# A change to a kernel

A Trainium2 kernel in raw Bass. Each change is traced through the code before it is run; then its result is given, and at the end why.

## The inputs

The reference program's inputs, by name, type and shape:

~~~text
L0_attn_x: float32 [2, 1024, 128]
L0_attn_W_attn: float32 [128, 384]
L0_attn_b_attn: float32 [384]
L0_attn_W_proj: float32 [128, 128]
L0_attn_b_proj: float32 [128]
L0_ffn_Wqkv: float32 [6, 128, 3072]
L0_ffn_q_scale: float32 [6, 64]
L0_ffn_k_scale: float32 [6, 64]
L0_ffn_Wo: float32 [6, 1024, 128]
L0_ffn_ln_g: float32 [6, 128]
L0_ffn_ln_b: float32 [6, 128]
L0_ffn_W1: float32 [6, 128, 682]
L0_ffn_b1: float32 [6, 682]
L0_ffn_W2: float32 [6, 341, 128]
L0_ffn_b2: float32 [6, 128]
~~~

## The kernel

This version passes the check below. Parts that the changes do not touch are left out, as marked.

~~~python
import concourse.bass as bass
from concourse import mybir
from contextlib import ExitStack
B, N, C, P = 2, 1024, 128, 128
TILES = B * N // P
PER_SEQ = N // P
DEPTH, HEADS, WIN = 6, 16, 32
D = 64
DA = C // HEADS
INNER = HEADS * D
FF = int(C * 4 * 2 / 3)
# ... lines 12 to 17 stand in the diff
PER_ROW = ROWS // DA
SUPER = 4
SUPERS = TILES // SUPER
HB = 8 * D
PAR = 9
# ... lines 23 to 29 stand in the diff
    with ctx:
        def sb(name, shape, dt=f32):
            return ctx.enter_context(nc.sbuf_tensor(name, shape, dt))
        def sem(name):
            return ctx.enter_context(nc.semaphore(name))
        x_nat = sb("x_nat", [P, TILES, C])
        nat2 = sb("nat2", [P, 2, TILES, C])
        y_nat, ln_nat = nat2[:, 0], nat2[:, 1]
# ... lines 38 to 47 left out
        ropeL = sb("ropeL", [P, 4, TILES, D])
        idf = sb("idf", [P, P])
        idb = sb("idb", [P, P], mybir.dt.uint16)
        sel = sb("sel", [P, PER_ROW])
# ... lines 52 to 57 stand in the diff
        def first_only(columns):
            at[0] += columns
            return vspace[:, at[0] - columns:at[0]]
        wa = first_only(3 * C)
# ... lines 62 to 70 stand in the diff
        shared = sb("shared", [P, 2 * HEADS * KEYS])
        wqkv0 = shared[:, 0:3 * INNER]
        kEach = shared[:, 3 * INNER:3 * INNER + 2 * PER_ROW * KEYS].rearrange("p (a h k) -> p a h k", a=2, h=PER_ROW)
        follows = sb("follows", [P, TILES])
# ... lines 75 to 85 left out
        kT = sb("kT", [P, 2, 8, KEYS])
        v_nat = sb("v_nat", [P, 2, INNER])
        nmax = sb("nmax", [P, 2, HEADS])
# ... lines 89 to 95 stand in the diff
        xf = shared[:, used:used + 2 * SUPER * P].rearrange("p (a t q) -> p a t q", a=2, t=SUPER)
        used += 2 * SUPER * P
        xn = sb("xn", [P, SUPER, C])
# ... lines 99 to 103 left out
        veps = sb("veps", [P, TILES])
        rstd = sb("rstd", [P, TILES])
        bank = [ctx.enter_context(nc.psum_tensor(f"bank{i}", [P, 512], f32)) for i in range(8)]
# ... lines 107 to 113 stand in the diff
        scl_loaded, qkv_loaded, wo_loaded = sem("scl_loaded"), sem("qkv_loaded"), sem("wo_loaded")
        ffn_loaded = sem("ffn_loaded")
        edge = sem("edge")
        init_done = sem("init_done")
        rope_ready = sem("rope_ready")
        w_split, w_rest = sem("w_split"), sem("w_rest")
        n_eps, n_pow, n_norm, n_step = sem("n_eps"), sem("n_pow"), sem("n_norm"), sem("n_step")
        lnT_full, lnT_free = sem("lnT_full"), sem("lnT_free")
        a_bias, a_xs, a_pj = sem("a_bias"), sem("a_xs"), sem("a_pj")
        a_q, a_k, a_v, a_prev, a_keys = sem("a_q"), sem("a_k"), sem("a_v"), sem("a_prev"), sem("a_keys")
# ... lines 124 to 129 stand in the diff
        pj_ready, pj_act, pj_dve = sem("pj_ready"), sem("pj_act"), sem("pj_dve")
        n2_ready, n2c_ready = sem("n2_ready"), sem("n2c_ready")
        pool_step, w_ready = sem("pool_step"), sem("w_ready")
# ... lines 133 to 138 stand in the diff
        ot_full, ot_evac = sem("ot_full"), sem("ot_evac")
        wo_done, y_free = sem("wo_done"), sem("y_free")
        f_x, f_t1, f_st, f_eps, f_pow, f_xn, f_t2, f_xnT = (sem(n) for n in (
            "f_x", "f_t1", "f_st", "f_eps", "f_pow", "f_xn", "f_t2", "f_xnT"))
# ... lines 143 to 149 stand in the diff
        def begin(eng, k):
            at_least(eng, phase, 4 * k)
        def end(eng):
# ... lines 153 to 166 left out
                layer(l, False)
            layer(DEPTH - 1, True)
        def seen(t, p):
# ... lines 170 to 175 stand in the diff
            for s in range(SUPERS):
                eng.dma_start(x_nat[:, s * SUPER:(s + 1) * SUPER, :],
# ... lines 178 to 194 stand in the diff
                eng.dma_start(vw[WIN:SPAN, p, 0, :], v_nat[0:HALF, p, :]).then_inc(v_seen[p], 16)
                eng.dma_start(vw[:, p, 1, :], v_nat[WIN:P, p, :]).then_inc(v_seen[p], 16)
                if not last:
                    at_least(eng, pv_done, t * 2)
                    eng.dma_start(vw[0:WIN, 1 - p, 0, :], v_nat[P - WIN:P, p, :]).then_inc(v_prev[1 - p], 16)
            for l in range(DEPTH):
                t0 = l * TILES
                if l == 0:
                    eng.dma_start(scl[:, :, :], scales[l, :, :, :]).then_inc(scl_loaded, 16)
                    eng.dma_start(wqkv0, Wqkv[l, :, :]).then_inc(qkv_loaded, 16)
                    eng.dma_start(wo[:, :, :], Wo[l, :, :].rearrange("(i p) c -> p i c", p=P)).then_inc(wo_loaded, 16)
                    eng.dma_start(w1[:, :], W1[l, :, :]).then_inc(ffn_loaded, 16)
                    eng.dma_start(w2[:, :, :], W2[l, :, :].rearrange("(i p) c -> p i c", p=P)).then_inc(ffn_loaded, 16)
                    eng.dma_start(vec[:, :], par[l, :, :]).then_inc(ffn_loaded, 16)
# ... lines 209 to 217 left out
                if l < DEPTH - 1:
                    eng.wait_ge(rope_ready, 4 * (l + 1))
                    eng.dma_start(scl[:, :, :], scales[l + 1, :, :, :]).then_inc(scl_loaded, 16)
                    eng.wait_ge(w_rest, 3 * (l + 1))
                    eng.dma_start(wqkv, Wqkv[l + 1, :, :]).then_inc(qkv_loaded, 16)
# ... lines 223 to 228 left out
                if l < DEPTH - 1:
                    eng.wait_ge(wo_done, 2 * TILES * (l + 1))
                    eng.dma_start(wo[:, :, :], Wo[l + 1, :, :].rearrange("(i p) c -> p i c", p=P)).then_inc(wo_loaded, 16)
                    eng.wait_ge(f_out, SUPERS * (l + 1))
                    eng.dma_start(w1[:, :], W1[l + 1, :, :]).then_inc(ffn_loaded, 16)
                    eng.dma_start(w2[:, :, :], W2[l + 1, :, :].rearrange("(i p) c -> p i c", p=P)).then_inc(ffn_loaded, 16)
                    eng.dma_start(vec[:, :], par[l + 1, :, :]).then_inc(ffn_loaded, 16)
# ... lines 236 to 240 left out
        @block.gpsimd
        def _(eng):
            def pow_norm(k, g):
                eng.wait_ge(n_eps, k * SUPERS + g + 1)
                nc.gpsimd.tensor_tensor(rstd[:, g * SUPER:(g + 1) * SUPER], veps[:, g * SUPER:(g + 1) * SUPER],
# ... lines 246 to 252 stand in the diff
            pow_norm(0, 0)
            pow_norm(0, 1)
            nc.gpsimd.memset(kT[:, :, :, :], 0.0).then_inc(init_done, 1)
            pow_norm(0, 2)
            pow_norm(0, 3)
            nc.gpsimd.memset(xB[:, :, :], 0.0).then_inc(init_done, 1)
            nc.gpsimd.memset(w_nat[:, :, :], 0.0).then_inc(init_done, 1)
            nc.gpsimd.memset(n2[:, :, :, :], 1e-24).then_inc(init_done, 1)
            eng.wait_ge(init_done, 9)
            def rotate(q_idx):
                for j in range(4):
# ... lines 264 to 267 left out
                    nc.gpsimd.tensor_tensor(tsum[:, r, :], tc_[:, r, :], ts_[:, r, :], ALU.add).then_inc(pool_step, 1)
                    eng.wait_ge(pool_step, Q * 2 + 2)
                    at_least(eng, tp_full, Q - 1)
                    nc.gpsimd.tensor_tensor(
                        w_nat[:, r, :].rearrange("p (h d) -> p h d", d=D), tsum[:, r, :].rearrange("p (h d) -> p h d", d=D),
                        rn[:, r, :].rearrange("p (h o) -> p h o", o=1).to_broadcast([P, 8, D]), ALU.mult).then_inc(w_ready, 1)
            end(eng)
            begin(eng, 1)
            def split_keys(t, p):
                if isinstance(t, int) and t == 0:
                    eng.wait_ge(c_loaded, CONSTS)
# ... lines 279 to 281 left out
                nc.gpsimd.tensor_tensor(
                    kEach[:, p, :, :], kT[:, p, 0, :].rearrange("p (o k) -> p o k", o=1).to_broadcast([P, PER_ROW, KEYS]),
                    sel[:, :].rearrange("p (h o) -> p h o", o=1).to_broadcast([P, PER_ROW, KEYS]),
# ... lines 285 to 288 left out
            def table(l, k):
                eng.wait_ge(scl_loaded, (l + 1) * 16)
                nc.gpsimd.tensor_tensor(
                    ropeL[:, k, :, :].rearrange("p (b t) d -> p b (t d)", b=B),
                    rope0[:, k, :, :].rearrange("p (o t) d -> p o (t d)", o=1).to_broadcast([P, B, PER_SEQ * D]),
                    scl[:, k, :].rearrange("p (o d) -> p o d", o=1).to_broadcast([P, TILES, D]),
                    ALU.mult).then_inc(rope_ready, 1)
            def rest(l, k, first=False):
                eng.wait_ge(w_split, l * 3 + k + 1)
                cols = slice(k * INNER, (k + 1) * INNER)
                nc.gpsimd.tensor_tensor(w_lo[:, cols], (wqkv0 if first else wqkv)[:, cols], w_hi[:, cols].bitcast(f32),
# ... lines 300 to 312 left out
            nc.gpsimd.memset(vw[0:WIN, 0, 0, :], 0.0).then_inc(init_done, 1)
            eng.wait_ge(init_done, 10)
# ... lines 315 to 336 left out
        @block.scalar
        def _(eng):
            def lnT(k):
                for s in range(SUPERS):
# ... lines 341 to 343 left out
                    tl = slice(s * SUPER, (s + 1) * SUPER)
# ... lines 345 to 356 left out
            def split(l, k, first=False):
# ... lines 358 to 360 left out
                cols = slice(k * INNER, (k + 1) * INNER)
                nc.scalar.activation(w_hi[:, cols], (wqkv0 if first else wqkv)[:, cols], ACT.Copy).then_inc(w_split, 1)
            def shifted(l, s):
                lo, tl = C // 2, slice(s * SUPER, (s + 1) * SUPER)
# ... lines 365 to 370 left out
            def qkv_first(t, p):
                eng.wait_ge(a_pj, t + 1)
                at_least(eng, a_s, t * 2 - 2)
                nc.scalar.activation(qT[:, p, 0, :], QKV[:, 0:P], ACT.Identity, scale=DA ** -0.5, bias=bias_q[:, 0:1]
                                     ).then_inc(a_q, 1)
                at_least(eng, a_keys, t - 1)
# ... lines 377 to 398 stand in the diff
                for i in range(4):
                    head = 8 * G + 2 * i + b
                    last = nc.scalar.activation(
                        prob[:, 4 * b + i, :], SB[b][:, i * SPAN:(i + 1) * SPAN], ACT.Exp,
                        bias=nmax[:, p, 8 * G + 4 * b + i:8 * G + 4 * b + i + 1], accum_out=lsum[:, p, head:head + 1])
                last.then_inc(p_ready, 1)
            def probs_out(t, G, b, at):
                eng.wait_ge(pt_full, t * 4 + (2 * G + b + 1))
                at_least(eng, pv_done, t * 2 + G)
                nc.scalar.activation(pT[:, 4 * b:4 * b + 4, :], RING[at][0:SPAN, :].rearrange("p (h q) -> p h q", h=4),
# ... lines 409 to 414 left out
            def values(t, p, j):
                eng.wait_ge(pj_ready, t * 6 + (V_AT[j] + 1))
                at_least(eng, v_seen[p], seen(t, p) - 32)
                at_least(eng, v_prev[1 - p], t * 8 - (0 if p == 0 else 8))
                nc.scalar.activation(v_nat[:, p, j * HB:(j + 1) * HB], PJ[V_AT[j] % 2][:, :], ACT.Copy).then_inc(pj_act, 1)
            def heads_out_T(t, G, at):
                eng.wait_ge(ot_full, t * 2 + (G + 1))
                at_least(eng, wo_done, t * 2 + (G - 1))
                nc.scalar.activation(oT[:, G, :], RING[at][:, :], ACT.Copy).then_inc(ot_evac, 1)
            def heads_T(t, p, j, at):
                eng.wait_ge(tp_full, t * 4 + (j + 1))
                at_least(eng, s_ready, t * 2 - 2)
                src = RING[at][:, :].rearrange("p (g q) -> p g q", g=4)
                g0 = 4 * (j // 2)
                dst = qT[:, p, g0:g0 + 4, :] if j % 2 == 0 else kT[:, p, g0:g0 + 4, WIN:KEYS]
                nc.scalar.activation(dst, src, ACT.Copy).then_inc(tp_free, 1)
            eng.wait_ge(init_done, 9)
# ... lines 432 to 435 left out
            copy_first(1, 1)
            eng.wait_ge(a_bias, 1)
            qkv_first(0, 0)
# ... lines 439 to 447 stand in the diff
                    qkv_first(t + 2, p)
                    copy_first(n + 3, 1 - p)
                if isinstance(n, int) and n in (0, 1, TILES - 2):
                    split(0, min(n, 2), True)
                if not opening:
# ... lines 453 to 458 stand in the diff
            lnT(1)
            end(eng)
            begin(eng, 3)
# ... lines 462 to 476 left out
            def layer(l, last):
                t0 = l * TILES
                def tile(t, n, p, opening, closing):
                    if closing:
                        shifted(l, 0)
                        shifted(l, 1)
                    exps(t, p, 0, 0)
                    if not closing:
                        square(t + 1, 0)
                    heads_T(t, p, 2, 6 if opening else 4)
                    if not opening:
                        heads_out_T(t - 1, 1, 6)
                    exps(t, p, 0, 1)
                    if not closing:
                        square(t + 1, 1)
                    heads_T(t, p, 3, 4)
                    if not closing and not (isinstance(n, int) and n == TILES - 2):
                        copy_input(n + 2, p)
                    probs_out(t, 0, 0, 6)
                    if not closing:
                        square(t + 1, 2)
                    probs_out(t, 0, 1, 4)
                    exps(t, p, 1, 0)
                    exps(t, p, 1, 1)
                    if closing:
                        normed_T(0)
                    else:
                        values(t + 1, 1 - p, 0)
                        heads_T(t + 1, 1 - p, 0, 6)
                    probs_out(t, 1, 0, 4)
                    if closing:
                        normed_T(1)
                    else:
                        square(t + 1, 3)
                        values(t + 1, 1 - p, 1)
                        heads_T(t + 1, 1 - p, 1, 6)
                    probs_out(t, 1, 1, 6)
                    heads_out_T(t, 0, 4)
                def normed_T(s):
# ... lines 516 to 521 left out
                    nc.scalar.activation(xnT[:, s % 2, :], T2[:, :], ACT.Identity, scale=vec[:, 0:1],
                                         bias=vec[:, 1:2]).then_inc(f_xnT, 1)
                def gate(s, i):
# ... lines 525 to 529 left out
                    nc.scalar.activation(gl[0:m, r, :], GATE[r][0:m, :], ACT.Gelu,
                                         bias=vec[0:m, 5 + i:6 + i]).then_inc(f_act, 1)
# ... lines 532 to 562 left out
            for s in range(SUPERS):
                eng.wait_ge(lnT_full, 2 * SUPERS + s + 1)
                nc.scalar.activation(y_nat[:, s * SUPER:(s + 1) * SUPER, :],
                                     bank[s][:, :].rearrange("p (t q) -> p t q", t=SUPER), ACT.Copy
                                     ).then_inc(lnT_free, 1)
        @block.vector
        def _(eng):
# ... lines 570 to 577 left out
            def deviations(g):
# ... lines 579 to 581 left out
                gl4 = slice(g * SUPER, (g + 1) * SUPER)
                nc.vector.tensor_scalar(veps[:, gl4], mv[:, gl4, 1], EPS, None, ALU.add).then_inc(n_eps, 1)
# ... lines 584 to 588 left out
                return last
            steps = [0]
            def maxima_first(t, p, G):
# ... lines 592 to 604 stand in the diff
                eng.wait_ge(a_linv, t + 1)
                at_least(eng, a_ot_full, t)
                nc.vector.tensor_tensor(
                    o_nat[:, 0, 0:C].rearrange("p (h d) -> p h d", d=DA), OB[:, 0:C].rearrange("p (h d) -> p h d", d=DA),
                    linv[:, p, :].rearrange("p (h o) -> p h o", o=1).to_broadcast([P, HEADS, DA]),
# ... lines 610 to 616 stand in the diff
                nc.vector.tensor_scalar(kT[:, p, 0, 0:WIN], kT[:, 1 - p, 0, P:KEYS], follows[:, bass.ds(n, 1)], None,
                                        ALU.mult).then_inc(a_prev, 1)
            def maxima(t, p, G):
                for b in range(2):
                    eng.wait_ge(s_ready, t * 2 + (G + 1))
                    nc.vector.tensor_reduce(nmax[:, p, 8 * G + 4 * b:8 * G + 4 * b + 4],
                                            SB[b][:, 0:4 * SPAN].rearrange("p (h k) -> p h k", h=4),
                                            AX.X, ALU.max, negate=True).then_inc(max_ready, 1)
            def heads_out(t, p, G):
                eng.wait_ge(pv_done, t * 2 + (G + 1))
                hs = slice(8 * G, 8 * G + 8)
                nc.vector.reciprocal(linv[:, p, hs], lsum[:, p, hs]).then_inc(linv_ready, 1)
                eng.wait_ge(linv_ready, t * 2 + (G + 1))
                nc.vector.tensor_tensor(
                    o_nat[:, G, :].rearrange("p (h d) -> p h d", d=D), OB[:, :].rearrange("p (h d) -> p h d", d=D),
                    linv[:, p, hs].rearrange("p (h o) -> p h o", o=1).to_broadcast([P, 8, D]),
                    ALU.mult).then_inc(o_evac, 1)
            def residual(t, n):
                eng.wait_ge(wo_done, t * 2 + 2)
                nc.vector.tensor_tensor(xB[:, n + 1, 0:1], YB[:, P - 1:P], xA[:, n, P:P + 1], ALU.add)
                nc.vector.tensor_tensor(xB[:, n, 1:P + 1], YB[:, 0:P], xA[:, n, 1:P + 1], ALU.add
                                        ).then_inc(y_free, 1)
            def copy_prev(t, n, p):
                at_least(eng, tp_free, t * 4)
                at_least(eng, s_ready, t * 2 - 2)
                nc.vector.tensor_scalar(kT[:, p, :, 0:WIN], kT[:, 1 - p, :, P:KEYS], follows[:, bass.ds(n, 1)], None,
                                        ALU.mult).then_inc(prev_ready, 1)
            def input_rest(t, n, p):
                eng.wait_ge(xs_ready, t * 2 + 2)
                for a, rows in ((1, slice(0, C // 2)), (0, slice(C // 2, C))):
                    nc.vector.tensor_tensor(xs_lo[rows, p, :], xA[rows, n, a:P + a], xs[rows, p, :].bitcast(f32),
                                            ALU.subtract).then_inc(xs_rest, 1)
            def rotary(t, n, j, fresh=False):
# ... lines 650 to 654 left out
                nc.vector.tensor_reduce(n2[:, r, :, 0], sq[:, r, :].rearrange(heads3, d=D), AX.X, ALU.add
                                        ).then_inc(n2_ready, 1)
                k = 2 * (j % 2)
                nc.vector.tensor_tensor(
                    tc_[:, r, :].rearrange(heads3, d=D), pj[:, :].rearrange(heads3, d=D),
                    ropeL[:, k, n, :].rearrange("p (o d) -> p o d", o=1).to_broadcast([P, 8, D]), ALU.mult)
                eng.wait_ge(n2_ready, Q + 1)
                nc.vector.tensor_reduce(n2c[:, r, :], n2[:, r, :, :], AX.X, ALU.max).then_inc(n2c_ready, 1)
                for a in range(2):
                    lo, hi = a * (D // 2), (1 - a) * (D // 2)
                    last = nc.vector.tensor_tensor(
                        ts_[:, r, :].rearrange(heads3, d=D)[:, :, lo:lo + D // 2],
                        pj[:, :].rearrange(heads3, d=D)[:, :, hi:hi + D // 2],
                        ropeL[:, k + 1, n, lo:lo + D // 2].rearrange("p (o d) -> p o d", o=1
                                                                     ).to_broadcast([P, 8, D // 2]), ALU.mult)
# ... lines 670 to 679 left out
            eng.wait_ge(c_loaded, CONSTS)
            nc.vector.tensor_scalar(bias_q[:, :], bias_c[:, 0:1], DA ** -0.5, None, ALU.mult).then_inc(a_bias, 1)
            copy_prev_first(0, 0, 0)
            copy_prev_first(1, 1, 1)
            maxima_first(0, 0, 0)
# ... lines 685 to 707 stand in the diff
                eng.wait_ge(a_y, t + 1)
                settle(nc.vector.bn_stats(stats[:, n, :], y_nat[:, n, :]))
            tiles(eng, tile_first, close, 0)
            end(eng)
            def add_up(g):
                g4 = slice(g * SUPER, (g + 1) * SUPER)
                settle(normalise(y_nat, 1, g))
                settle(nc.vector.tensor_tensor(x_nat[:, g4, :], x_nat[:, g4, :], ln_nat[:, g4, :], ALU.add))
# ... lines 716 to 742 left out
            def final_moments(g):
                eng.wait_ge(lnT_free, g + 1)
                moments(y_nat, g)
                deviations(g)
            def layer(l, last):
                t0 = l * TILES
                def norm_stats(s):
# ... lines 750 to 758 left out
                    nc.vector.tensor_scalar(veps[:, 0:SUPER], mv[:, 0:SUPER, 1], EPS, None, ALU.add).then_inc(f_eps, 1)
# ... lines 760 to 768 left out
                def hidden(s, i):
# ... lines 770 to 773 left out
                    nc.vector.scalar_tensor_tensor(hid[0:m, s % 2, i, :], UP[r][0:m, :], vec[0:m, 2 + i:3 + i],
                                                   gl[0:m, r, :], ALU.add, ALU.mult).then_inc(f_hid, 1)
                def output(s):
# ... lines 777 to 781 left out
                    nc.vector.scalar_tensor_tensor(xA[:, t4, 1:P + 1], y4, vec[:, 8:9], xB[:, t4, 1:P + 1],
                                                   ALU.add, ALU.add).then_inc(f_out, 1)
                def tile(t, n, p, opening, closing):
                    maxima(t, p, 0)
                    if closing:
                        norm_stats(0)
                    if not opening:
                        heads_out(t - 1, 1 - p, 1)
                        if not (isinstance(n, int) and n == 1):
                            residual(t - 2, n - 2)
                    if closing:
                        norm(0)
                        norm_stats(1)
                    else:
                        rotary(t + 1, n + 1, 0)
                        rotary(t + 1, n + 1, 1)
                    maxima(t, p, 1)
                    if closing:
                        norm(1)
                    else:
                        rotary(t + 1, n + 1, 2)
                    heads_out(t, p, 0)
                    if not closing:
                        copy_prev(t + 1, n + 1, 1 - p)
                        if not (isinstance(n, int) and n == TILES - 2):
                            input_rest(t + 2, n + 2, p)
                        rotary(t + 1, n + 1, 3)
# ... lines 809 to 848 left out
            def final_sum(g):
                g4 = slice(g * SUPER, (g + 1) * SUPER)
                settle(normalise(y_nat, 3, g))
                nc.vector.tensor_tensor(x_nat[:, g4, :], x_nat[:, g4, :], ln_nat[:, g4, :], ALU.add).then_inc(out_ready, 1)
# ... lines 853 to 857 left out
        @block.tensor
        def _(eng):
            def transposes(src, g):
                for j in range(SUPER):
                    last = nc.tensor.transpose(bank[g][:, j * P:(j + 1) * P], src(g * SUPER + j), idf[:, :])
# ... lines 863 to 869 left out
                transposes(lambda n: xA[:, n, 1:P + 1], g)
            def scores_first(t, n, p, G):
                eng.wait_ge(a_q, t + 1)
# ... lines 873 to 908 stand in the diff
                for k in range(2):
                    nc.tensor.matmul(QKV[:, k * P:(k + 1) * P], wa[:, k * C:(k + 1) * C], xs0[:, p, :], start=True, stop=True)
                nc.tensor.matmul(QKV[:, 2 * P:3 * P], xs0[:, p, :], wa[:, 2 * C:3 * C], start=True, stop=True
# ... lines 912 to 956 stand in the diff
                eng.wait_ge(prev_ready, t + 1)
                at_least(eng, p_ready, t * 4 + 2 * G)
                for b in range(2):
                    nc.tensor.matmul(SB[b][:, 0:4 * SPAN], idb[:, :].bitcast(bf16),
                                     msk[:, n, :].bitcast(bf16).rearrange("p (o k) -> p o k", o=1).to_broadcast([P, 4, SPAN]),
                                     start=True, stop=False, skip_group_check=True)
                for i in range(4):
                    g, cols = 4 * G + i, slice(i * SPAN, (i + 1) * SPAN)
                    for half in range(2):
                        qs, ks = slice(half * HALF, (half + 1) * HALF), slice(half * HALF, half * HALF + SPAN)
                        for b in range(2):
                            rows = slice(b * D, (b + 1) * D)
                            last = nc.tensor.matmul(SB[b][qs, cols], qT[rows, p, g, qs], kT[rows, p, g, ks],
                                                    start=False, stop=True, skip_group_check=True)
                last.then_inc(s_ready, 1)
            def transpose_probs(t, G, b, at):
                eng.wait_ge(p_ready, t * 4 + (2 * G + b + 1))
                for i in range(4):
                    last = nc.tensor.transpose(RING[at][0:SPAN, i * P:(i + 1) * P], prob[:, 4 * b + i, :], idf[:, :])
                last.then_inc(pt_full, 1)
            def weigh_values(t, p, G):
                eng.wait_ge(pt_evac, t * 4 + (2 * G + 2))
                at_least(eng, o_evac, t * 2 + G)
                eng.wait_ge(v_seen[p], seen(t, p))
                at_least(eng, v_prev[p], prev_in(t, p))
                for i in range(4):
                    for b in range(2):
                        head, a = 8 * G + 2 * i + b, (2 * i + b) * D
                        for half in range(2):
                            qs = slice(half * HALF, (half + 1) * HALF)
                            last = nc.tensor.matmul(OB[qs, a:a + D], pT[:, 4 * b + i, qs],
                                                    vw[:, p, half, head * D:(head + 1) * D], start=True, stop=True,
# ... lines 989 to 1001 left out
            def transpose_heads(t, j, at):
                eng.wait_ge(w_ready, t * 4 + (j + 1))
                for i in range(4):
                    last = nc.tensor.transpose(RING[at][:, i * P:(i + 1) * P], w_nat[:, j % 2, i * P:(i + 1) * P], idf[:, :])
                last.then_inc(tp_full, 1)
            def transpose_out(t, G, at):
                eng.wait_ge(o_evac, t * 2 + (G + 1))
                for i in range(4):
                    last = nc.tensor.transpose(RING[at][:, i * P:(i + 1) * P], o_nat[:, G, i * P:(i + 1) * P], idf[:, :])
                last.then_inc(ot_full, 1)
            def project_out(t, G):
# ... lines 1013 to 1015 left out
                for i in range(4):
                    last = nc.tensor.matmul(YB[:, 0:P], wo[:, 4 * G + i, :], oT[:, G, i * P:(i + 1) * P],
                                            start=G == 0 and i == 0, stop=G == 1 and i == 3)
                last.then_inc(wo_done, 1)
            eng.wait_ge(c_loaded, CONSTS)
# ... lines 1021 to 1048 left out
            def layer(l, last):
# ... lines 1050 to 1084 left out
                def tile(t, n, p, opening, closing):
# ... lines 1086 to 1107 left out
                    eng.wait_ge(tp_free, t * 4 + (2 if opening else 3))
# ... lines 1109 to 1131 left out
                    if closing:
# ... lines 1133 to 1141 left out
                    if closing:
# ... lines 1143 to 1181 left out
def _constants():
    import numpy as np
    f = np.float32
    half = np.arange(0, D, 2, dtype=f)
    inv_freq = (f(1.0) / f(10000.0) ** (half / f(D))).astype(f)
    t = np.arange(N, dtype=f)
    freqs = t[:, None] * inv_freq[None, :]
    freqs = np.concatenate([freqs, freqs], -1)
    base = (half + f(0.4 * D)) / f(1.4 * D)
    scale = base[None, :] ** ((t - f(N // 2)) / f(WIN // 2))[:, None]
    scale = np.concatenate([scale, scale], -1).astype(f)
    cos, sin = np.cos(freqs), np.sin(freqs)
    sign = np.concatenate([-np.ones(D // 2, f), np.ones(D // 2, f)])
    inv = f(1.0) / scale
    tabs = np.stack([cos * scale, sin * sign * scale, cos * inv * f(8), sin * sign * inv * f(8)])
    rope = tabs.reshape(4, PER_SEQ, P, D).transpose(2, 0, 1, 3).astype(f)
    i = np.arange(P)[:, None]
    tile = np.arange(TILES)[:, None, None] % PER_SEQ
# ... lines 1200 to 1216 stand in the diff
    scales = np.stack([qs, swap(qs), ks, swap(ks)], 1)
    scales = A(np.broadcast_to(scales[:, None], (DEPTH, P, 4, D)))
    par = np.zeros((DEPTH, P, PAR), np.float32)
    b1 = np.asarray(L0_ffn_b1)
    par[:, :, 0], par[:, :, 1], par[:, :, 8] = np.asarray(L0_ffn_ln_g), np.asarray(L0_ffn_ln_b), np.asarray(L0_ffn_b2)
    for i, (a, m) in enumerate(FF_CHUNKS):
        par[:, :m, 2 + i] = b1[:, a:a + m]
# ... lines 1224 to 1235 stand in the diff
    out = nc.dram_tensor("out", (B * N, C), mybir.dt.float32, kind="ExternalOutput").ap()
    build(nc, *aps, out)
    r = run_bass_kernel_spmd(nc, [ins], core_ids=[0])
    return r.results[0]["out"].reshape(B, N, C)
~~~

## The check

Each version is built for the chip and then run in the instruction-level simulator with its race detector on. The run must end, and the outputs must be finite and agree with the reference within bounds. A version can fail by a data race, a semaphore race, a deadlock, NaN or inf, wrong values, a read of memory that it has not written, or a refusal by the build. The simulator fills memory that was never written with NaN and refuses most reads of bytes that still belong to an earlier tile.

## Change 1, to the kernel above

~~~diff
--- before.py
+++ after.py
@@ -12,6 +12,7 @@
 KEYS = WIN + P
 HALF = P // 2
 SPAN = HALF + WIN
+BLOCKS, SEEN = P // WIN, 2 * WIN
 FF_CHUNKS = [(0, 128), (128, 128), (256, FF - 256)]
 CHUNKS = HEADS // 2
 ROWS = 32
@@ -23,7 +24,7 @@
 EPS = 1e-5
 QK_AT, V_AT = [0, 1, 2, 4], [3, 5]
 COLUMN = [0, INNER, HB, 2 * INNER, INNER + HB, 2 * INNER + HB]
-def build(nc, x, Wa, ba, Wp, bp, Wqkv, Wo, scales, W1, W2, par, rope, ident, identb, mask, select, out):
+def build(nc, x, Wa, ba, Wp, bp, Wqkv, Wo, scales, W1, W2, par, rope, ident, identb, mask, mask_block, select, out):
     f32, f32r, bf16 = mybir.dt.float32, mybir.dt.float32r, mybir.dt.bfloat16
     ALU, ACT, AX = mybir.AluOpType, mybir.ActivationFunctionType, mybir.AxisListType
     ctx = ExitStack()
@@ -52,6 +53,7 @@
         bias_c = sb("bias_c", [P, 3])
         bias_q = sb("bias_q", [P, 1])
         msk = sb("msk", [P, TILES, SPAN], mybir.dt.uint16)
+        mskB = sb("mskB", [P, TILES, SEEN], mybir.dt.uint16)
         vspace = sb("vspace", [P, 4 * INNER])
         vw = vspace[0:SPAN, :].rearrange("p (r h c) -> p r h c", r=2, h=2)
         at = [0]
@@ -62,9 +64,9 @@
         bias_p = first_only(C)
         wp = first_only(C)
         xs0 = first_only(2 * P).rearrange("p (r q) -> p r q", r=2)
-        vw1 = first_only(4 * C)[0:SPAN, :].rearrange("p (r h c) -> p r h c", r=2, h=2)
-        prob1 = first_only(8 * SPAN).rearrange("p (h k) -> p h k", h=8)
-        pT1 = first_only(8 * P)[0:SPAN, :].rearrange("p (h q) -> p h q", h=8)
+        vw1 = first_only(4 * C).rearrange("p (r w c) -> p r w c", r=2, w=BLOCKS)
+        prob1 = first_only(8 * SEEN)
+        pT1 = first_only(4 * P).rearrange("p (h q) -> p h q", h=4)
         flat2 = nat2[:, :, :, :].rearrange("p a t c -> p (a t c)")
         wqkv = flat2[:, 0:3 * INNER]
         sq = flat2[:, 3 * INNER:3 * INNER + 2 * HB].rearrange("p (r c) -> p r c", r=2)
@@ -89,7 +91,8 @@
         prob = sb("prob", [P, 8, SPAN])
         lsum = sb("lsum", [P, 2, HEADS])
         linv = sb("linv", [P, 2, HEADS])
-        pT = sb("pT", [SPAN, 8, P])
+        pTF = sb("pT", [P, 8, P])
+        pT = pTF[0:SPAN, :, :]
         o_nat = sb("o_nat", [P, 2, HB])
         oT = sb("oT", [P, 2, HB])
         used = 2 * 3 * SUPER * P
@@ -107,7 +110,7 @@
         PJ, SB, OB, YB = bank[0:2], bank[2:4], bank[5], bank[7]
         RING = {4: bank[4], 6: bank[6]}
         S1, QKV = (bank[2:4], bank[0:2]), bank[7]
-        PROB1, PT1 = (prob[:, :, :], prob1), (pT[:, :, :], pT1)
+        PROB1, PT1 = (prob[:, :, :].rearrange("p h k -> p (h k)")[:, 0:8 * SEEN], prob1), (pTF[:, 0:4, :], pT1)
         phase = sem("phase")
         x_in = [sem(f"x_in{s}") for s in range(SUPERS)]
         c_loaded = sem("c_loaded")
@@ -124,6 +127,7 @@
         a_s, a_max, a_p = sem("a_s"), sem("a_max"), sem("a_p")
         a_pt_full, a_pt_evac, a_pv = sem("a_pt_full"), sem("a_pt_evac"), sem("a_pv")
         a_seen, a_before = [sem("a_seen0"), sem("a_seen1")], [sem("a_before0"), sem("a_before1")]
+        a_pv_half = sem("a_pv_half")
         a_linv, a_o, a_ot_full, a_ot_evac = sem("a_linv"), sem("a_o"), sem("a_ot_full"), sem("a_ot_evac")
         a_wo, a_y = sem("a_wo"), sem("a_y")
         xs_ready, xs_rest = sem("xs_ready"), sem("xs_rest")
@@ -133,6 +137,7 @@
         tp_full, tp_free, prev_ready = sem("tp_full"), sem("tp_free"), sem("prev_ready")
         s_ready, max_ready, p_ready = sem("s_ready"), sem("max_ready"), sem("p_ready")
         pt_full, pt_evac, pv_done = sem("pt_full"), sem("pt_evac"), sem("pv_done")
+        pv_begun = sem("pv_begun")
         v_seen = [sem("v_seen0"), sem("v_seen1")]
         v_prev = [sem("v_prev0"), sem("v_prev1")]
         linv_ready, o_evac = sem("linv_ready"), sem("o_evac")
@@ -143,7 +148,7 @@
         f_gate, f_act, f_up, f_hid, f_down, f_out = (sem(n) for n in (
             "f_gate", "f_act", "f_up", "f_hid", "f_down", "f_out"))
         out_ready, out_stored = sem("out_ready"), sem("out_stored")
-        CONSTS = 16 * 9
+        CONSTS = 16 * 10
         def at_least(eng, s, value):
             if not (isinstance(value, int) and value <= 0):
                 eng.wait_ge(s, value)
@@ -170,6 +175,10 @@
             return t * 16 + (32 if p == 0 else 16)
         def prev_in(t, p):
             return t * 8 + (0 if p == 0 else 8)
+        def seen_block(t, p):
+            return 4 * seen(t, p)
+        def prev_block(t, p):
+            return 2 * prev_in(t, p)
         block = ctx.enter_context(nc.Block())
         @block.sync
         def _(eng):
@@ -178,17 +187,23 @@
                               x[s * SUPER * P:(s + 1) * SUPER * P, :].rearrange("(t p) c -> p t c", p=P)
                               ).then_inc(x_in[s], 16)
             for dst, src in ((idf[:, :], ident), (idb[:, :], identb), (wa, Wa), (wp, Wp),
-                             (bias_c[:, :], ba), (bias_p, bp), (msk[:, :, :], mask),
+                             (bias_c[:, :], ba), (bias_p, bp), (msk[:, :, :], mask), (mskB[:, :, :], mask_block),
                              (rope0[:, :, :, :], rope), (sel[:, :], select)):
                 eng.dma_start(dst, src).then_inc(c_loaded, 16)
             def move_first(t, p, last=False):
                 eng.wait_ge(a_v, t + 1)
                 at_least(eng, a_pv, t * 2 - 2)
-                eng.dma_start(vw1[WIN:SPAN, p, 0, :], v_nat[0:HALF, p, 0:C]).then_inc(a_seen[p], 16)
-                eng.dma_start(vw1[:, p, 1, :], v_nat[WIN:P, p, 0:C]).then_inc(a_seen[p], 16)
+                for b in range(2):
+                    cols = slice(b * C // 2, (b + 1) * C // 2)
+                    eng.dma_start(vw1[b * SEEN + WIN:(b + 1) * SEEN, p, 0, :], v_nat[0:WIN, p, cols]).then_inc(a_seen[p], 16)
+                    for w in range(1, BLOCKS):
+                        eng.dma_start(vw1[b * SEEN:(b + 1) * SEEN, p, w, :], v_nat[(w - 1) * WIN:(w + 1) * WIN, p, cols]
+                                      ).then_inc(a_seen[p], 16)
                 if not last:
                     at_least(eng, a_pv, t * 2)
-                    eng.dma_start(vw1[0:WIN, 1 - p, 0, :], v_nat[P - WIN:P, p, 0:C]).then_inc(a_before[1 - p], 16)
+                    for b in range(2):
+                        eng.dma_start(vw1[b * SEEN:b * SEEN + WIN, 1 - p, 0, :],
+                                      v_nat[P - WIN:P, p, b * C // 2:(b + 1) * C // 2]).then_inc(a_before[1 - p], 16)
             def move_values(t, p, last=False):
                 eng.wait_ge(pj_act, t * 6 + 6)
                 at_least(eng, pv_done, t * 2 - 2)
@@ -246,7 +261,7 @@
                                         half_neg[:, 0:SUPER], ALU.pow).then_inc(n_pow, 1)
             nc.gpsimd.memset(half_neg[:, :], -0.5).then_inc(init_done, 1)
             nc.gpsimd.memset(follows[:, :], 1.0).then_inc(init_done, 1)
-            nc.gpsimd.memset(vw1[0:WIN, 0, 0, :], 0.0).then_inc(init_done, 1)
+            nc.gpsimd.memset(vw1[:, 0, 0, :], 0.0).then_inc(init_done, 1)
             nc.gpsimd.memset(xA[:, :, :], 0.0).then_inc(init_done, 1)
             eng.wait_ge(init_done, 4)
             nc.gpsimd.memset(follows[:, 0:TILES:PER_SEQ], 0.0).then_inc(init_done, 1)
@@ -377,22 +392,22 @@
                 at_least(eng, a_prev, t)
                 nc.scalar.activation(kT[:, p, 0, WIN:KEYS], QKV[:, P:2 * P], ACT.Identity, bias=bias_c[:, 1:2]
                                      ).then_inc(a_k, 1)
-                at_least(eng, a_seen[p], seen(t, p) - 32)
-                at_least(eng, a_before[1 - p], t * 8 - (0 if p == 0 else 8))
+                at_least(eng, a_seen[p], seen_block(t, p) - 128)
+                at_least(eng, a_before[1 - p], t * 16 - (0 if p == 0 else 16))
                 nc.scalar.activation(v_nat[:, p, 0:C], QKV[:, 2 * P:3 * P], ACT.Copy).then_inc(a_v, 1)
             def exps_first(t, p, G, b):
                 eng.wait_ge(a_max, t * 4 + (2 * G + b + 1))
-                at_least(eng, a_pt_full, t * 4 + (2 * G + b - 3))
+                at_least(eng, a_pt_full, t * 2 + (G - 1))
                 for i in range(4):
-                    head = 8 * G + 4 * b + i
+                    head, slot = 8 * G + 4 * b + i, 2 * i + b
                     last = nc.scalar.activation(
-                        PROB1[G][:, 4 * b + i, :], S1[G][b][:, i * SPAN:(i + 1) * SPAN], ACT.Exp,
+                        PROB1[G][:, slot * SEEN:(slot + 1) * SEEN], S1[G][b][:, i * SEEN:(i + 1) * SEEN], ACT.Exp,
                         bias=nmax[:, p, head:head + 1], accum_out=lsum[:, p, head:head + 1])
                 last.then_inc(a_p, 1)
             def heads_out_first(t):
                 eng.wait_ge(a_ot_full, t + 1)
                 at_least(eng, a_wo, t)
-                nc.scalar.activation(oT[:, 0, 0:P], RING[4][:, 0:P], ACT.Identity, bias=bias_c[:, 2:3]).then_inc(a_ot_evac, 1)
+                nc.scalar.activation(oT[:, 0, 0:P], RING[6][:, 0:P], ACT.Identity, bias=bias_c[:, 2:3]).then_inc(a_ot_evac, 1)
             def exps(t, p, G, b):
                 eng.wait_ge(max_ready, t * 4 + (2 * G + b + 1))
                 at_least(eng, pt_full, t * 4 + (2 * G + b - 1))
@@ -439,9 +454,9 @@
             copy_first(2, 0)
             qkv_first(1, 1)
             exps_first(0, 0, 0, 0)
+            exps_first(0, 0, 0, 1)
             def tile_first(t, n, p, opening, closing):
                 ahead = not (isinstance(n, int) and n >= TILES - 2)
-                exps_first(t, p, 0, 1)
                 exps_first(t, p, 1, 0)
                 exps_first(t, p, 1, 1)
                 if ahead:
@@ -453,6 +468,7 @@
                     heads_out_first(t - 1)
                 if not closing:
                     exps_first(t + 1, 1 - p, 0, 0)
+                    exps_first(t + 1, 1 - p, 0, 1)
             tiles(eng, tile_first, lambda t, n, p: heads_out_first(t), 0)
             end(eng)
             begin(eng, 2)
@@ -592,13 +608,13 @@
                 for b in range(2):
                     eng.wait_ge(a_s, t * 2 + (G + 1))
                     nc.vector.tensor_reduce(nmax[:, p, 8 * G + 4 * b:8 * G + 4 * b + 4],
-                                            S1[G][b][:, 0:4 * SPAN].rearrange("p (h k) -> p h k", h=4),
+                                            S1[G][b][:, 0:4 * SEEN].rearrange("p (h k) -> p h k", h=4),
                                             AX.X, ALU.max, negate=True).then_inc(a_max, 1)
-            def probs_first(t, G, b):
-                eng.wait_ge(a_pt_full, t * 4 + (2 * G + b + 1))
+            def probs_first(t, G):
+                eng.wait_ge(a_pt_full, t * 2 + (G + 1))
                 at_least(eng, a_pv, t * 2 + (G - 1))
-                nc.vector.tensor_copy(PT1[G][:, 4 * b:4 * b + 4, :],
-                                      RING[4 + 2 * b][0:SPAN, :].rearrange("p (h q) -> p h q", h=4)).then_inc(a_pt_evac, 1)
+                nc.vector.tensor_copy(PT1[G][:, :, :], RING[4 + 2 * G][:, :].rearrange("p (h q) -> p h q", h=4)
+                                      ).then_inc(a_pt_evac, 1)
             def heads_out_first(t, p):
                 eng.wait_ge(a_pv, t * 2 + 2)
                 nc.vector.reciprocal(linv[:, p, :], lsum[:, p, :]).then_inc(a_linv, 1)
@@ -610,7 +626,7 @@
                     ALU.mult).then_inc(a_o, 1)
             def residual_first(t, n):
                 eng.wait_ge(a_wo, t + 1)
-                nc.vector.tensor_tensor(y_nat[:, n, :], RING[6][:, 0:C], bias_p, ALU.add).then_inc(a_y, 1)
+                nc.vector.tensor_tensor(y_nat[:, n, :], RING[4][:, 0:C], bias_p, ALU.add).then_inc(a_y, 1)
             def copy_prev_first(t, n, p):
                 at_least(eng, a_k, t)
                 at_least(eng, a_keys, t - 1)
@@ -685,23 +701,20 @@
             maxima_first(0, 0, 1)
             def tile_first(t, n, p, opening, closing):
                 ahead = not (isinstance(n, int) and n >= TILES - 2)
-                probs_first(t, 0, 0)
+                probs_first(t, 0)
+                if not closing:
+                    maxima_first(t + 1, 1 - p, 0)
                 if not opening:
                     heads_out_first(t - 1, 1 - p)
                 if ahead:
                     copy_prev_first(t + 2, n + 2, p)
-                probs_first(t, 0, 1)
-                if not closing:
-                    maxima_first(t + 1, 1 - p, 0)
-                if not opening:
-                    residual_first(t - 1, n - 1)
                 if not closing:
                     maxima_first(t + 1, 1 - p, 1)
                 if not opening:
+                    residual_first(t - 1, n - 1)
                     eng.wait_ge(a_y, t)
                     nc.vector.bn_stats(stats[:, n - 1, :], y_nat[:, n - 1, :])
-                probs_first(t, 1, 0)
-                probs_first(t, 1, 1)
+                probs_first(t, 1)
             def close(t, n, p):
                 heads_out_first(t, p)
                 residual_first(t, n)
@@ -873,36 +886,42 @@
                 eng.wait_ge(a_keys, t + 1)
                 at_least(eng, a_p, t * 4 + (2 * G - 2))
                 for b in range(2):
-                    nc.tensor.matmul(S1[G][b][:, 0:4 * SPAN], idb[:, :].bitcast(bf16),
-                                     msk[:, n, :].bitcast(bf16).rearrange("p (o k) -> p o k", o=1).to_broadcast([P, 4, SPAN]),
+                    nc.tensor.matmul(S1[G][b][:, 0:4 * SEEN], idb[:, :].bitcast(bf16),
+                                     mskB[:, n, :].bitcast(bf16).rearrange("p (o k) -> p o k", o=1).to_broadcast([P, 4, SEEN]),
                                      start=True, stop=False, skip_group_check=True)
-                for half in range(2):
-                    qs, ks = slice(half * HALF, (half + 1) * HALF), slice(half * HALF, half * HALF + SPAN)
+                for w in range(BLOCKS):
+                    qs, ks = slice(w * WIN, (w + 1) * WIN), slice(w * WIN, w * WIN + SEEN)
                     for b in range(2):
                         rows = slice((2 * G + b) * ROWS, (2 * G + b + 1) * ROWS)
-                        last = nc.tensor.matmul(S1[G][b][qs, 0:4 * SPAN].rearrange("p (h k) -> p h k", h=4),
+                        last = nc.tensor.matmul(S1[G][b][qs, 0:4 * SEEN].rearrange("p (h k) -> p h k", h=4),
                                                 qT[rows, p, 0, qs], kEach[rows, p, :, ks],
                                                 start=False, stop=True, skip_group_check=True)
                 last.then_inc(a_s, 1)
-            def transpose_probs_first(t, G, b):
-                eng.wait_ge(a_p, t * 4 + (2 * G + b + 1))
+            def transpose_probs_first(t, G):
+                eng.wait_ge(a_p, t * 4 + (2 * G + 2))
                 for i in range(4):
-                    last = nc.tensor.transpose(RING[4 + 2 * b][0:SPAN, i * P:(i + 1) * P], PROB1[G][:, 4 * b + i, :], idf[:, :])
+                    last = nc.tensor.transpose(RING[4 + 2 * G][:, i * P:(i + 1) * P],
+                                               PROB1[G][:, 2 * i * SEEN:2 * (i + 1) * SEEN], idf[:, :])
                 last.then_inc(a_pt_full, 1)
-            def weigh_first(t, p, G):
-                eng.wait_ge(a_pt_evac, t * 4 + (2 * G + 2))
-                if G == 0:
-                    at_least(eng, a_o, t)
-                    eng.wait_ge(a_seen[p], seen(t, p))
-                    at_least(eng, a_before[p], prev_in(t, p))
-                for h in range(8):
-                    head = 8 * G + h
-                    for half in range(2):
-                        qs = slice(half * HALF, (half + 1) * HALF)
-                        last = nc.tensor.matmul(OB[qs, head * DA:(head + 1) * DA], PT1[G][:, h, qs],
-                                                vw1[:, p, half, head * DA:(head + 1) * DA], start=True, stop=True,
+            def weigh_first(t, p, G, b):
+                if b == 0:
+                    eng.wait_ge(a_pt_evac, t * 2 + (G + 1))
+                    if G == 0:
+                        at_least(eng, a_o, t)
+                        eng.wait_ge(a_seen[p], seen_block(t, p))
+                        at_least(eng, a_before[p], prev_block(t, p))
+                else:
+                    eng.wait_ge(a_pv_half, t * 2 + (G + 1))
+                eng.sem_inc(pv_begun, 1)
+                rows = slice(b * SEEN, (b + 1) * SEEN)
+                for i in range(4):
+                    head = 8 * G + 4 * b + i
+                    for w in range(BLOCKS):
+                        qs = slice(w * WIN, (w + 1) * WIN)
+                        last = nc.tensor.matmul(OB[qs, head * DA:(head + 1) * DA], PT1[G][rows, i, qs],
+                                                vw1[rows, p, w, (4 * G + i) * DA:(4 * G + i + 1) * DA], start=True, stop=True,
                                                 skip_group_check=True)
-                last.then_inc(a_pv, 1)
+                last.then_inc(a_pv if b else a_pv_half, 1)
             def project_first(t, p):
                 eng.wait_ge(a_xs, t + 1)
                 at_least(eng, a_v, t)
@@ -912,45 +931,40 @@
                                  ).then_inc(a_pj, 1)
             def transpose_out_first(t):
                 eng.wait_ge(a_o, t + 1)
-                nc.tensor.transpose(RING[4][:, 0:P], o_nat[:, 0, 0:C], idf[:, :]).then_inc(a_ot_full, 1)
+                nc.tensor.transpose(RING[6][:, 0:P], o_nat[:, 0, 0:C], idf[:, :]).then_inc(a_ot_full, 1)
             def project_out_first(t):
                 eng.wait_ge(a_ot_evac, t + 1)
-                nc.tensor.matmul(RING[6][:, 0:C], oT[:, 0, 0:P], wp, start=True, stop=True).then_inc(a_wo, 1)
+                nc.tensor.matmul(RING[4][:, 0:C], oT[:, 0, 0:P], wp, start=True, stop=True).then_inc(a_wo, 1)
             def tile_first(t, n, p, opening, closing):
                 if not (isinstance(n, int) and n >= TILES - 2):
                     project_first(t + 2, p)
-                at_least(eng, a_pt_evac, t * 4 - 1)
-                transpose_probs_first(t, 0, 0)
-                at_least(eng, a_pt_evac, t * 4)
-                transpose_probs_first(t, 0, 1)
+                at_least(eng, a_y, t - 1)
+                transpose_probs_first(t, 0)
                 if not opening:
-                    weigh_first(t - 1, 1 - p, 1)
+                    weigh_first(t - 1, 1 - p, 1, 0)
                 if not closing:
                     scores_first(t + 1, n + 1, 1 - p, 0)
                 if not opening:
-                    eng.wait_ge(a_pt_evac, t * 4 + 1)
-                    transpose_out_first(t - 1)
+                    weigh_first(t - 1, 1 - p, 1, 1)
                 if not closing:
                     scores_first(t + 1, n + 1, 1 - p, 1)
                 if not opening:
-                    eng.wait_ge(a_pt_evac, t * 4 + 2)
+                    transpose_out_first(t - 1)
+                weigh_first(t, p, 0, 0)
+                if not opening:
+                    eng.wait_ge(a_pt_evac, t * 2 + 1)
                     project_out_first(t - 1)
-                weigh_first(t, p, 0)
-                if opening:
-                    eng.wait_ge(a_pt_evac, t * 4 + 1)
+                    weigh_first(t, p, 0, 1)
+                    eng.wait_ge(a_ot_evac, t)
+                    transpose_probs_first(t, 1)
                 else:
-                    eng.wait_ge(a_ot_evac, t)
-                transpose_probs_first(t, 1, 0)
-                if opening:
-                    eng.wait_ge(a_pt_evac, t * 4 + 2)
-                else:
-                    eng.wait_ge(a_y, t)
-                transpose_probs_first(t, 1, 1)
+                    transpose_probs_first(t, 1)
+                    weigh_first(t, p, 0, 1)
             def close_first(t, n, p):
-                weigh_first(t, p, 1)
-                eng.wait_ge(a_pt_evac, t * 4 + 3)
+                weigh_first(t, p, 1, 0)
+                weigh_first(t, p, 1, 1)
                 transpose_out_first(t)
-                eng.wait_ge(a_pt_evac, t * 4 + 4)
+                eng.wait_ge(a_y, t)
                 project_out_first(t)
             def scores(t, n, p, G):
                 eng.wait_ge(tp_free, t * 4 + (2 * G + 2))
@@ -1200,17 +1214,21 @@
     key = np.arange(SPAN)[None, :] + np.where(i < HALF, -WIN, WIN)
     seen = (key <= i) & (key >= i - WIN)
     mask = np.where(seen[None] & ((key >= 0)[None] | (tile > 0)), 0.0, -1e30).transpose(1, 0, 2).astype(f)
+    row, kk = i % WIN, np.arange(SEEN)[None, :]
+    block = (kk >= row) & (kk <= row + WIN)
+    there = (kk >= WIN) | (i >= WIN)
+    mask_block = np.where(block[None] & (there[None] | (tile > 0)), 0.0, -1e30).transpose(1, 0, 2).astype(f)
     eye = np.eye(P, dtype=f)
     def bf16_bits(a):
         return (np.ascontiguousarray(a).view(np.uint32) >> 16).astype(np.uint16)
-    return np.ascontiguousarray(rope), eye, bf16_bits(eye), bf16_bits(mask)
+    return np.ascontiguousarray(rope), eye, bf16_bits(eye), bf16_bits(mask), bf16_bits(mask_block)
 def kernel(L0_attn_x, L0_attn_W_attn, L0_attn_b_attn, L0_attn_W_proj, L0_attn_b_proj, L0_ffn_Wqkv, L0_ffn_q_scale,
            L0_ffn_k_scale, L0_ffn_Wo, L0_ffn_ln_g, L0_ffn_ln_b, L0_ffn_W1, L0_ffn_b1, L0_ffn_W2, L0_ffn_b2):
     import numpy as np
     import concourse.bacc as bacc
     from concourse.bass_utils import run_bass_kernel_spmd
     A = np.ascontiguousarray
-    rope, eye, eyeb, mask = _constants()
+    rope, eye, eyeb, mask, mask_block = _constants()
     def swap(s):
         return np.concatenate([s[:, D // 2:], s[:, :D // 2]], -1)
     qs, ks = np.asarray(L0_ffn_q_scale), np.asarray(L0_ffn_k_scale)
@@ -1224,12 +1242,14 @@
         par[:, :m, 5 + i] = b1[:, FF + a:FF + a + m]
     w2 = np.zeros((DEPTH, 3 * P, C), np.float32)
     w2[:, :FF] = np.asarray(L0_ffn_W2)
+    wa = np.array(L0_attn_W_attn)
+    wa[:, 2 * C:] = wa[:, 2 * C:].reshape(C, 2, 2, 4, DA).transpose(0, 2, 1, 3, 4).reshape(C, C)
     ins = {
-        "x": A(np.asarray(L0_attn_x).reshape(B * N, C)), "w_attn": A(L0_attn_W_attn),
+        "x": A(np.asarray(L0_attn_x).reshape(B * N, C)), "w_attn": A(wa),
         "b_attn": A(np.asarray(L0_attn_b_attn).reshape(3, C).T), "w_proj": A(L0_attn_W_proj),
         "b_proj": A(np.broadcast_to(np.asarray(L0_attn_b_proj), (P, C))), "w_qkv": A(L0_ffn_Wqkv),
         "w_o": A(L0_ffn_Wo), "scales": scales, "w_1": A(L0_ffn_W1), "w_2": w2, "vectors": par, "rope": rope,
-        "identity": eye, "identity_bf16": eyeb, "mask": mask, "select": np.tile(np.repeat(np.eye(PER_ROW, dtype=np.float32), DA, 0), (P // ROWS, 1)),
+        "identity": eye, "identity_bf16": eyeb, "mask": mask, "mask_block": mask_block, "select": np.tile(np.repeat(np.eye(PER_ROW, dtype=np.float32), DA, 0), (P // ROWS, 1)),
     }
     nc = bacc.Bacc("TRN2", target_bir_lowering=False, num_devices=1)
     aps = [nc.dram_tensor(k, a.shape, mybir.dt.from_np(a.dtype), kind="ExternalInput").ap() for k, a in ins.items()]
~~~

### Trace

1. The hunks in order.
- Constants: BLOCKS=4, SEEN=64. New input `mask_block`; `mskB` is [128,16,64] uint16, 2048 B per partition.
- `vw1`, `prob1`, `pT1` reshaped in `vspace`; `pTF` has 128 partitions; `PROB1`, `PT1` renamed views.
- New semaphores `a_pv_half`, `pv_begun`; CONSTS=160; `seen_block`, `prev_block`.
- `move_first` makes eight block DMAs plus two for the next tile. The `vw1` memset covers all partitions.
- ScalarE: waits in `qkv_first`, slots in `exps_first`, bank 6 in `heads_out_first`, new exps order.
- VectorE: `probs_first` per G, bank 4 in `residual_first`, new order.
- TensorE: scores in four blocks, paired transposes, `weigh_first` split by b, banks 4 and 6 exchanged.
- Host: block mask, permuted V columns of `w_attn`.

2. Space. `first_only` totals 384+128+128+256=896, then +512 (`vw1`), +512 (`prob1`), +512 (`pT1`) = 2432, under 4096. `vw1` is 2·4·64=512 columns. The SBUF growth is 2 KiB, since [SPAN,...] already reserved its bytes on all partitions. The constant DMAs number ten, so 16·10 matches. The dict order mask, mask_block, select agrees with `build`.

3. Is the mask right? Query i=32w+row and key index kk stand for relative key 32w-32+kk. Causality gives kk<=row+32 and the window gives kk>=row, as in `block`. Keys before a sequence are kk<32 with i<32, as in `there`. Broadcasting gives (16,128,64), transposed to (128,16,64). Each query sees at least itself, so no row is wholly masked. `mskB` is loaded before use, under the CONSTS wait.

4. Are heads and values matched? The host permutation stores V as (b,G,i,d), so head 8G+4b+i lies at b*64+(4G+i)*8. The DMA takes columns b*64..b*64+63 to rows b*64.., and `weigh_first` reads `(4G+i)*DA`. Those agree. Probabilities go to slot 2i+b; the transpose of slots 2i and 2i+1 puts b=0 on rows 0-63 and b=1 on 64-127. Output goes to `head * DA`, natural order, so the unpermuted bias `bias_c[:, 2:3]` fits.

5. Key windows. w=0 uses kT 0..63, previous 32 plus current 0..31; the DMAs fill `vw1` likewise. w=1 uses kT 32..95, current 0..63, and `v_nat[0:64]`. w=3 uses 96..159, current 64..127. All agree.

6. Does the wider memset race with the first DMA into `vw1[32:64,0,0]`? GpSimd increments: half_neg, follows, vw1, xA, follows slice, kT, xB, w_nat, n2, nine in all. ScalarE waits `init_done, 9` before `qkv_first(0, 0)`, and the DMA waits `a_v`. Ordered. The previous rows of tile 0 are rows 0-31 and 64-95, both zeroed. At tile 8 the copied values are finite and masked.

7. DMA counts. A tile gives 8·16=128 on `a_seen[p]`: t=0 gives 4·32=128; t=1, p=1 gives 4·(16+16)=128; t=14 gives 4·256=1024, eight same-parity tiles. `a_before` gets 32 per move: t=1, p=1 gives 2·16=32; t=2 gives 2·16=32. `qkv_first(2)` waits 128 and 32; `qkv_first(3)` waits 128 and 48-16=32. Can two tiles' DMAs fill one count? `a_v` for t+2 comes only after the full `a_seen` count for t, so no. For `a_before`, the later move waits `a_pv, t*2`, which follows the PE wait for the earlier one.

8. Buffer reuse. `exps_first` waits `a_pt_full` 2t+G-1, the transpose of PROB1[G] for t-1. `probs_first(t,G)` waits `a_pv` 2t+G-1, the b=1 half of (t-1,G), behind b=0. `scores_first` waits `a_p` 4t+2G-2, both exps of t-1 on those banks.

9. VectorE now runs `maxima_first(t+1,..,0)` before `heads_out_first(t-1,..)`, so `a_max` no longer protects lsum[1-p]. Can exps of t+1 overwrite it before the reciprocal? ScalarE runs `heads_out_first(t - 1)` first, waiting `a_ot_full` t, whose transpose waits `a_o` t, after the reciprocal. Closed. nmax[1-p] is rewritten only after `a_s` 2t+3, behind `a_p` 4t+2, past all exps of t-1.

10. Banks 4 and 6, steady t. `transpose_probs_first(t,0)` writes bank 4 after `a_y` t-1, the residual of t-2. At t=1 that wait vanishes; the evacuation was awaited by `weigh_first(0,..,0,0)` with `a_pt_evac` 1. `project_out_first(t-1)` waits `a_pt_evac` 2t+1. Bank 6: `transpose_out_first(t-1)` comes after the wait 2t in `weigh_first(t-1,..,1,0)`; `transpose_probs_first(t,1)` waits `a_ot_evac` t. In the close, `a_y` t frees bank 4.

11. Row tiles in one bank. The Trainium skill's PSUM page says TensorE writes from different row tiles of one tiling mode into one bank × quadrant collide. Scores keep one row group per bank after the full-height mask matmul. `weigh_first` uses rows 0-63 and 64-127 on OB. b=0 to b=1: the wait on `a_pv_half` 2t+G+1, increment on the last b=0 matmul. Tile t-1 to t: `a_o` t. G=0,b=1 to G=1,b=0 in steady trips: `a_pt_evac` 2t+2 follows transposes issued after the b=1 half, and the tensor engine page has matmuls completing in program order.

12. The opening trip differs: the transposes for G=1 precede `weigh_first(0,p,0,1)`, and `probs_first(0,1)` waits no `a_pv`. Can the b=1 half overlap `weigh_first(0,..,1,0)`? Between them on the PE stand `project_first(2)` and four 128-row transposes, which use all row groups and complete in order after the b=1 half. The transposes also wait `a_p` 6. No overlap remains, though no semaphore states it.

13. Progress, middle t. Scores(t+1,0) needs `a_p` 4t+2, from the previous trip. Scores(t+1,1) needs 4t+4: exps(t,1) need `a_max` 4t+4, from the previous VectorE trip. The transpose of outputs needs `a_o` t, from `a_pv` 2t, already issued; VectorE reaches it after `a_s` 2t+3, also issued. ScalarE's `qkv_first(t+2)` needs `a_before` from a DMA waiting `a_pv` 2t, issued. `a_wo` t feeds the residual, then `probs_first(t,1)`. At t=0 no output waits exist. At t=15 no t+1 work is asked, and the close awaits `a_pv` 32 and `a_y` 15, both supplied. No cycle.

14. Operands. Starts 0/32/64/96 for block outputs and 0/64 for 64-row inputs match the tensor engine page. The 256-column outputs fit a bank. The mask matmul sets bits in all quadrants, so `start=False` adds. `pv_begun` is incremented by PE alone, and no printed line waits on it. The fully written 128 columns of each transposed slot pair leave nothing unwritten.

15. Nothing found fails. The riskiest access is the two row halves writing OB; `eng.wait_ge(a_pv_half, ...)` closes the direct pair, and the full-height matmuls close the opening one. The forecast is a pass, with residual risk in that opening pair.

Verdict before the run: it passes the check (chance of passing: 80 in 100).

### Result

The version failed with a data race.

~~~text
PsumBankConflict: PSUM bank conflict (core 0): PE WRITE(bank5) and the earlier PE WRITE(bank5) both use PSUM bank 5, partitions 0-31, and nothing orders them: the earlier instruction is PE instruction #102 and engine PE is only synchronized with PE instructions through #89. PSUM collision: two Tensor Engine matmuls from different row tiles (stationary operands at SBUF partitions 64 and 0, tiling mode 64x32) write the same PSUM bank quadrant (partitions 0-31 and 0-31) without ordering. The PE array runs different row tiles of one tiling mode concurrently; on trn2 this is NRT error 1004 (PSUM_COLLISION) at 4 or more fp32 columns per matmul and silently wrong sums at 1-2 columns.
Prior Instruction I-6644 :  PE Matmult out=[dt.float32@bank5_set+56:[[512, 32], [1, 8]]] in=[dt.float32@vspace_set+263064:[[4096, 64], [1, 8]], dt.float32@pT_set+65920:[[1024, 64], [1, 32]]] start_tensor_calc=True stop_tensor_calc=True tile_size=(64, 32) tile_position=(64, 0) 
Current Instruction I-6660 :  PE Matmult out=[dt.float32@bank5_set+64:[[512, 32], [1, 8]]] in=[dt.float32@vspace_set+928:[[4096, 64], [1, 8]], dt.float32@vspace_set+1920:[[4096, 64], [1, 32]]] start_tensor_calc=True stop_tensor_calc=True tile_size=(64, 32) tile_position=(0, 0) 
~~~

## Trying a fix

The message names two writes to bank 5, partitions 0-31. The earlier, PE #102, starts at partition 64 and column 56: head 7, so G=0, b=1, tile 0. The current one starts at partition 0 and column 64: head 8, G=1, b=0. In the opening trip the new `else` issues `transpose_probs_first(t, 1)` before `weigh_first(t, p, 0, 1)`. Counting back, the b=1 half is #90 to #105 and the last transpose #89. `weigh_first(0, .., 1, 0)` waits for `a_pt_evac` 2, which proves only #89. Step 12 took the later full-height matmuls for an ordering, but no wait covers the half. A repair can put it ahead of a completion that is awaited. The order of the steady trips does so with the existing wait; the other row switches and the close already have one.

~~~diff
--- before.py
+++ after.py
@@ -959,6 +959,6 @@
                     transpose_probs_first(t, 1)
                 else:
+                    weigh_first(t, p, 0, 1)
                     transpose_probs_first(t, 1)
-                    weigh_first(t, p, 0, 1)
             def close_first(t, n, p):
                 weigh_first(t, p, 1, 0)
~~~

The G=1 transposes now follow the b=1 half, so `a_pt_evac` 2 proves that half complete before `weigh_first(0, .., 1, 0)`, as in steady trips. No count or space changes. The moved half needs only `a_pv_half` 1, from the half just before it, and its operands were awaited there, so no cycle arises. The risk left is a second fault that this early one hid, in later tiles or in the close; the recount of banks 4, 5 and 6 finds none. Chance of passing: 88 in 100.

The patched version passed the check.

The run confirms that no two unordered row halves meet in `bank5` once the opening trip issues the b=1 half before the G=1 transposes; it was not run on a chip. The patch cures the fault with a wait that was already there, `a_pt_evac` 2. In the opening trip the G=1 transposes no longer stand between the b=0 half and the b=1 half of G=0. The rest of the change is kept, and the printed code shows no other place to mend.

## Why change 1 failed

The rule comes from the message and the PSUM page of the Trainium skill: writes from different row tiles of one tiling mode to one bank and quadrant need software synchronization. Before the change, every matmul of `weigh_first` read its operands from partition 0 on, so no switch of row tile existed in `bank5` and queue order was enough.

Harm on a chip is unclear. Three projection matmuls and four transposes of full height stand between the pair, and the skill's tensor engine page has matmuls complete in program order; this was not run on a chip.

The trace in hindsight. Step 12 reached the exact place and closed it wrongly. It wrote "No overlap remains, though no semaphore states it". It assumed that full-height matmuls and in-order completion stand in for a semaphore. The PSUM page cited in step 11 leaves that synchronization to software, and the race detector asks for an ordering between the accesses.

Step 12 had set down the order of the opening trip and the missing `a_pv` wait in `probs_first(0,1)`. It did not state that the b=0 branch of `weigh_first` waits only for `a_pt_evac` when G is 1. Asking which PE instructions that count proves complete would have shown the gap. The patched version changes the answer to that question by its issue order alone.

Step 12 also named the wrong projection. `project_first(2)` opens trip 0, before the b=1 half; the one between the pair is `project_first(3)`, issued in trip 1. Step 11's waits for the steady trips hold, but step 15's claim that full-height matmuls close the opening pair does not.

To carry over. When matmuls from different row tiles of one tiling mode write one PSUM bank and quadrant, trace each change of row tile, in the opening trip as well, to an explicit drain between them or to a wait that stands before the later writes and whose increment proves the earlier ones complete. Intervening full-height matmuls are not such a wait.
